# A change to a kernel

A Trainium2 kernel in raw Bass. Each change is traced through the code before it is run; then its result is given, and at the end why.

## The inputs

From the reference program:

~~~python
kernel_name = 'mk_decoder_preln_d4_seqx_r8_38d19d'
~~~

The reference program's inputs, by name, type and shape:

~~~text
x: float32 [32, 64, 256]
ctx_2048: float32 [32, 64, 256]
mask_Bx1xSxS_fk0: float32 [32, 1, 64, 64]
L0_attn_Wq: float32 [256, 256]
L0_attn_bq: float32 [256]
L0_attn_Wk: float32 [256, 256]
L0_attn_bk: float32 [256]
L0_attn_Wv: float32 [256, 256]
L0_attn_bv: float32 [256]
L0_attn_Wo: float32 [256, 256]
L0_attn_bo: float32 [256]
L0_xattn_w: float32 [256]
L0_xattn_u: float32 [256]
L0_ffn_w_gate: float32 [1024, 256]
L0_ffn_w_up: float32 [1024, 256]
L0_ffn_w_down: float32 [256, 1024]
L1_attn_wq: float32 [256, 256]
L1_attn_wk: float32 [256, 64]
L1_attn_wv: float32 [256, 64]
L1_attn_wo: float32 [256, 256]
L1_xattn_Wq: float32 [256, 256]
L1_xattn_Wg: float32 [256, 256]
L1_xattn_bg: float32 [256]
L1_xattn_Wkv: float32 [512, 256]
L1_xattn_Wo: float32 [256, 256]
L1_ffn_w1: float32 [704, 256]
L1_ffn_w2: float32 [704, 256]
L1_ffn_w3: float32 [256, 704]
L2_attn_Win: float32 [1024, 256]
L2_attn_Wconv: float32 [512, 1, 4]
L2_attn_bconv: float32 [512]
L2_attn_Wx: float32 [160, 512]
L2_attn_Wdt: float32 [512, 128]
L2_attn_bdt: float32 [512]
L2_attn_Wout: float32 [256, 512]
L2_attn_A_log: float32 [512, 16]
L2_attn_D: float32 [512]
L2_xattn_Wq: float32 [256, 256]
L2_xattn_Wk: float32 [256, 256]
L2_xattn_Wv: float32 [256, 256]
L2_xattn_Wo: float32 [256, 256]
L2_xattn_gate: float32 [1, 32, 1, 1]
L2_ffn_gate_W_packed: int32 [2048, 128]
L2_ffn_gate_scales: float32 [2048, 8]
L2_ffn_up_W_packed: int32 [2048, 128]
L2_ffn_up_scales: float32 [2048, 8]
L2_ffn_down_W_packed: int32 [256, 1024]
L2_ffn_down_scales: float32 [256, 64]
L3_attn_Wqkv: float32 [8192, 256]
L3_attn_Wz: float32 [4096, 256]
L3_attn_Wb: float32 [32, 256]
L3_attn_Wa: float32 [32, 256]
L3_attn_conv_w: float32 [8192, 4]
L3_attn_dt_bias: float32 [32]
L3_attn_A_log: float32 [32]
L3_attn_norm_w: float32 [128]
L3_attn_Wout: float32 [256, 4096]
L3_xattn_decay: float32 []
L3_xattn_W_in: float32 [256, 256]
L3_xattn_b_in: float32 [256]
L3_xattn_W_out: float32 [256, 256]
L3_xattn_b_out: float32 [256]
L3_xattn_gamma: float32 [256]
L3_xattn_beta: float32 [256]
L3_ffn_gate_w: float32 [256, 32]
L3_ffn_wg: float32 [32, 256, 96]
L3_ffn_wu: float32 [32, 256, 96]
L3_ffn_wd: float32 [32, 96, 256]
L3_ffn_sg: float32 [256, 192]
L3_ffn_su: float32 [256, 192]
L3_ffn_sd: float32 [192, 256]
~~~

## The kernel

This version passes the check below. Parts that the changes do not touch are left out, as marked.

~~~python
from contextlib import ExitStack
import numpy as np
import concourse.bass as bass
from concourse import mybir
F32 = mybir.dt.float32
BF16 = mybir.dt.bfloat16
I32 = mybir.dt.int32
ALU = mybir.AluOpType
ACT = mybir.ActivationFunctionType
AX = mybir.AxisListType
P = 128
B, S, D = 32, 64, 256
TOK = B * S
NT = TOK // P
BPT = P // S
DC = D // P
CH = 512
NCH = TOK // CH
TPC = CH // P
# ... lines 20 to 33 left out
    def sb(self, name, shape, dt=F32):
        return self.ctx.enter_context(self.nc.sbuf_tensor(f"{self.tag}_{name}", shape, dt))
    def ps(self, name, shape, dt=F32):
        return self.ctx.enter_context(self.nc.psum_tensor(f"{self.tag}_{name}", shape, dt))
    def sem(self, *names):
        s = [self.ctx.enter_context(self.nc.semaphore(f"{self.tag}_{n}")) for n in names]
        self.ctx.callback(self.zero, s)
        return s[0] if len(s) == 1 else s
# ... lines 42 to 44 left out
            def _(sp):
                for sem in sems:
                    sp.sem_clear(sem)
# ... lines 48 to 55 left out
        xv = x.rearrange("(t b) s d -> (b s) t d", b=BPT)
# ... lines 57 to 59 left out
            def _(sp):
                sp.dma_start(g.ident[:, :], ident).then_inc(x_loaded, 16)
                sp.dma_start(g.X[:, :, :], xv).then_inc(x_loaded, 16)
                sp.sem_inc(cx_free, 1)
                with nc.sync.Fori(0, NCH) as i:
                    sp.wait_ge(cx_free, 1)
                    sp.sem_inc(cx_free, -1)
                    sp.dma_start(cx[:, :, :], cv[:, bass.ds(i * TPC, TPC), :]).then_inc(cx_loaded, 16)
            @block.tensor
            def _(pe):
                pe.wait_ge(x_loaded, 32)
                pe.sem_inc(t_free, 1)
                with nc.tensor.Fori(0, NCH) as i:
                    pe.wait_ge(cx_loaded, 16)
                    pe.sem_inc(cx_loaded, -16)
                    pe.wait_ge(t_free, 1)
                    pe.sem_inc(t_free, -1)
                    for c in range(DC):
                        for j in range(TPC):
                            mm = pe.transpose(pt[c][:, j * P:(j + 1) * P], cx[:, j, c * P:(c + 1) * P], g.ident[:, :])
                    mm.then_inc(t_ready, 1)
            @block.scalar
            def _(act):
                with nc.scalar.Fori(0, NCH) as i:
                    act.wait_ge(t_ready, 1)
                    act.sem_inc(t_ready, -1)
                    act.sem_inc(cx_free, 1)
                    act.activation(g.CT[:, 0, bass.ds(i * CH, CH)], pt[0][:, :], ACT.Copy)
                    act.activation(g.CT[:, 1, bass.ds(i * CH, CH)], pt[1][:, :], ACT.Copy).then_inc(t_free, 1)
            @block.gpsimd
            def _(pool):
                pool.memset(g.ones[:, :], 1.0)
                pool.memset(g.eps[:, :], LN_EPS)
# ... lines 93 to 163 left out
            def _(pe):
                for i in range(NCH if turned else 0):
                    pe.wait_ge(xd_ready, i + 1)
                    pe.wait_ge(xa_ready, i + 1)
                    for c in range(DC):
                        for j in range(TPC):
                            src = g.XN[:, i * TPC + j, c * P:(c + 1) * P] if step == 1 else g.XN[:, i * TPC + j, c::2]
                            mm = pe.transpose(pt[:, i, c, j * P:(j + 1) * P], src, g.ident[:, :])
                        mm.then_inc(t0_ready if c == 0 else t1_ready, 1)
def attention(nc, g, tag, w, hd, scale, rope=False, bias=False, mask_dram=None, gate=None):
    H = D // hd
    R = 32 // hd
    PP = R // 2
    SW = DC * R * S
# ... lines 178 to 191 left out
        cs = s.sb("cs", [P, 2, S])
# ... lines 193 to 198 left out
        t1 = s.sb("t1", [P, 4, P])
        t2 = s.sb("t2", [P, 4, P])
# ... lines 201 to 229 left out
        def take(eng, sem, n=1):
# ... lines 231 to 243 left out
            def _(sp):
                for dst, name in consts:
                    sp.dma_start(dst[tuple(slice(None) for _ in dst.shape)], w[name]).then_inc(w_loaded, 16)
                if mask_dram is not None:
                    sp.dma_start(mall[:, :, :], mask_dram.rearrange("(t b) o q k -> (b o q) t k", b=BPT)).then_inc(w_loaded, 16)
# ... lines 249 to 317 left out
                def turn(par, rd, after_rotary=False):
                    if rope and after_rotary:
                        take(pe, rot_free)
                    if rd >= 2:
                        take(pe, pt_copied)
                    sp4 = sc[par][:, :, :].rearrange("p r (h k) -> p (r h) k", k=S)
                    for n in range(4):
                        pr = n * NRD + rd
                        mm = pe.transpose(ptr[:, rd % 2, n * P:(n + 1) * P],
                                          sp4[:, 2 * pr:2 * pr + 2, :].rearrange("p h k -> p (h k)"), g.ident[:, :])
                    mm.then_inc(pt_ready, 1)
# ... lines 329 to 624 left out
        wu = s.sb("wu", [P, 2, DC])
        ws, om, op, no, a2, e2, e1, tv, yT = [s.sb(n, [P, TOK]) for n in
                                              ("ws", "om", "op", "no", "a2", "e2", "e1", "tv", "yT")]
# ... lines 628 to 634 left out
            def _(sp):
                sp.dma_start(wu[:, :, :], a["wkv_wu"]).then_inc(loaded, 16)
# ... lines 637 to 685 left out
            def _(act):
                for c in range(DC):
                    act.wait_ge(pre_ready, 1)
                    act.sem_inc(pre_ready, -1)
                    act.activation(a2[:, :], a2[:, :], ACT.Exp)
                    act.activation(e2[:, :], e2[:, :], ACT.Exp).then_inc(exp_ready, 1)
                    act.wait_ge(pre_ready, 1)
                    act.sem_inc(pre_ready, -1)
                    act.activation(e1[:, :], e1[:, :], ACT.Exp)
                    act.activation(no[:, :], no[:, :], ACT.Exp).then_inc(exp_ready, 1)
            @block.tensor
            def _(pe):
                for c in range(DC):
                    pe.wait_ge(yT_ready, 1)
                    pe.sem_inc(yT_ready, -1)
                    for n in range(NCH):
                        for j in range(TPC):
                            t0 = (n * TPC + j) * P
                            mm = pe.transpose(pt[:, n, j * P:(j + 1) * P], yT[:, t0:t0 + P], g.ident[:, :])
                        mm.then_inc(t_ready, 1)
def bit_ffn(nc, g, tag, wg_d, wu_d, wd_d, hidden, add_eps):
    HP = -(-hidden // (2 * P)) * 2 * P
    HC, HW = HP // P, HP // 2
# ... lines 709 to 731 left out
        pg = s.ps("pg", [P, 2, 512])
        pu = s.ps("pu", [P, 2, 512])
        ph = s.ps("ph", [P, HP], BF16)
        px = s.ps("px", [P, D], BF16)
        py = s.ps("py", [P, D])
        pw = s.ps("pw", [P, 4])
        w_loaded = [s.sem(f"w{k}_loaded") for k in range(3)]
# ... lines 739 to 754 left out
            def _(sp):
                for k, d in enumerate((wg_d, wu_d, wd_d)):
                    sp.dma_start(wf[k][:, :], d.rearrange("p a b -> p (a b)")).then_inc(w_loaded[k], 16)
# ... lines 758 to 900 left out
                def down(t):
                    pe.wait_ge(hqT_ready, t + 1)
                    if t == 0:
                        pe.wait_ge(wq_ready, 3)
                    else:
                        pe.wait_ge(y_added, t)
                    for c in range(HC):
                        mm = pe.matmul(py[:, :], hqT[t % 2][:, c * P:(c + 1) * P], wq[2][:, c * D:(c + 1) * D], start=c == 0,
                                       stop=c == HC - 1)
                    mm.then_inc(y_ready, 1)
# ... lines 911 to 934 left out
def l1_xattn(nc, g, a):
    layer_norm(nc, g, "1x")
    EPS = 1e-6
    with ExitStack() as ctx:
        s = Scope(nc, ctx, "lin")
        wq, wg, wo = [s.sb(n, [P, DC, D]) for n in ("wq", "wg", "wo")]
# ... lines 941 to 956 left out
        py = s.ps("py", [P, 2, D])
# ... lines 958 to 964 left out
        JOBS = [("Q", 0), ("Q", 1), ("G", 0), ("G", 1), ("K", 0), ("K", 1), ("K", 2), ("K", 3)]
        turn = {(n, j): n * len(JOBS) + i for n in range(NCH) for i, j in enumerate(JOBS)}
        def feature(n, j):
            return n * 6 + (j[1] if j[0] == "Q" else 2 + j[1])
        with nc.Block() as block:
            @block.sync
            def _(sp):
                for dst, n in loads:
                    sp.dma_start(dst[tuple(slice(None) for _ in dst.shape)], a[n]).then_inc(w_loaded, 16)
            @block.gpsimd
            def _(pool):
                for k in range(3):
                    last = pool.memset(vb[k][:, :, P:2 * P], 1.0)
                last.then_inc(ones_ready, 1)
            @block.tensor
            def _(pe):
                pe.wait_ge(w_loaded, nl)
                def job(n, kind, c):
                    i = turn[n, (kind, c)]
                    bank = pr[i % 3]
                    if i >= 3:
                        pe.wait_ge(pr_free[i % 3], i // 3)
                    for kc in range(DC):
                        if kind == "K":
                            t0 = (n * TPC + c) * P
# ... lines 990 to 1018 left out
                def project(n, h):
# ... lines 1020 to 1023 left out
                    for k in range(2):
                        t0 = (2 * h + k) * P
# ... lines 1026 to 1056 left out
            def _(act):
# ... lines 1058 to 1060 left out
                def job(n, kind, c):
                    i = turn[n, (kind, c)]
                    bank = pr[i % 3]
# ... lines 1064 to 1104 left out
            def _(dve):
                dve.wait_ge(w_loaded, nl)
                dve.tensor_scalar(bg[:, :], bg[:, :], -1.0, None, ALU.mult).then_inc(bg_ready, 1)
                def features(n, kind, c):
                    f = feature(n, (kind, c))
                    w = CH if kind == "Q" else D
                    dst = qT[n % 2][:, c, :] if kind == "Q" else kk[(n * TPC + c) % 3][:, :]
                    dve.wait_ge(fe_ready, f + 1)
                    dve.scalar_tensor_tensor(dst, fe[f % 3][:, 0:w], 1.0, fr[f % 3][:, 0:w], ALU.min, ALU.add).then_inc(f_ready, 1)
                def mask(n, j):
                    dve.wait_ge(ks_ready, n * TPC + j + 1)
                    for b in range(BPT):
                        last = dve.tensor_tensor(kvm[:, j, b, :, :].rearrange("p c (w d) -> p (c w) d", w=2),
# ... lines 1118 to 1163 left out
def l2_attn(nc, g, a):
    layer_norm(nc, g, "2a")
    DI, N, K, R = 512, 16, 4, 128
    IC = DI // P
    NQ = TOK // CH
    NB, NUB, NHC = 4, 3, 8
    NU = NQ * IC * N
    with ExitStack() as ctx:
# ... lines 1172 to 1195 left out
        py = s.ps("py", [P, 2, CH])
# ... lines 1197 to 1199 left out
        (w_loaded, a_exp, pp0_free, pp1_free, raw_ready, tap_ready, conv_ready, hs_ready, z_ready, x_ready, dtin_ready,
         bc_ready, bc_stored, d_ready, sp_ready, m_ready, dt_ready, da_ready, ub_ready, scan_done,
         hc_ready, hp_ready, add_done, skip_done, zs_ready, yz_ready, o_ready) = s.sem(
# ... lines 1203 to 1206 left out
        bcn_loaded = [s.sem(f"bcn{k}_loaded") for k in range(NB)]
# ... lines 1208 to 1224 left out
        turn = {key: i for i, key in enumerate(order)}
        def bank(q, j):
# ... lines 1227 to 1260 left out
        with nc.Block() as block:
            @block.sync
            def _(sp):
                for dst, n in loads:
                    sp.dma_start(dst[tuple(slice(None) for _ in dst.shape)], a[n]).then_inc(w_loaded, 16)
# ... lines 1266 to 1270 left out
                for i in range(NU // 2):
# ... lines 1272 to 1276 left out
                    if i >= NB:
                        last = 2 * (i - NB) + 1
                        sp.wait_ge(ub_ready, last + 1)
                        sp.wait_ge(hc_ready, dve_count[last])
                        if pool_count[last]:
                            sp.wait_ge(hp_ready, pool_count[last])
                    sp.dma_start(bcn[i % NB][:, :, :], bct[q % 2][n:n + 1, :, :].broadcast_to([P, 2, CH])).then_inc(bcn_loaded[i % NB], 16)
            @block.tensor
            def _(pe):
                pe.wait_ge(w_loaded, nl)
                def job(q, j):
# ... lines 1288 to 1294 left out
                    if kind in "HZ":
                        oc = c if kind == "H" else IC + c
                        for kc in range(DC):
                            mm = pe.matmul(out, win[:, kc, oc * P:(oc + 1) * P], xt[:, kc, :], start=kc == 0, stop=kc == DC - 1)
                        mm.then_inc(raw_ready if kind == "H" else z_ready, 1)
                    elif kind == "X":
                        pe.wait_ge(hs_ready, IC * (q + 1))
                        cs = slice(0, R) if c == 0 else slice(R, R + 2 * N)
# ... lines 1303 to 1316 left out
                def unit(u):
                    k, n, cc = split(u)
                    if pooled(u):
                        pe.wait_ge(hp_ready, pool_count[u])
                        src = hp[(pool_count[u] - 1) % 2]
                    else:
                        pe.wait_ge(hc_ready, dve_count[u])
                        src = hc[(dve_count[u] - 1) % NHC]
# ... lines 1325 to 1327 left out
                    pe.matmul(py[:, turn_ % 2, :], g.ident[:, :], src[:, :], start=n == 0, stop=n == N - 1).then_inc(add_done, 1)
                schedule(job, unit, lambda t: None, {})
            @block.scalar
            def _(act):
                act.preload_act_table_set("natural_log_exp_and_others")
                act.wait_ge(w_loaded, nl)
                act.activation(al[:, :, :], al[:, :, :], ACT.Exp).then_inc(a_exp, 1)
                def job(q, j):
                    kind, c = j
                    if kind == "H":
                        out, free, uses = bank(q, j)
                        act.wait_ge(raw_ready, q * IC + c + 1)
                        act.activation(acc[:, c, :], out, ACT.Copy, scale=tap(K - 1, c)).then_inc(tap_ready, 1)
                    elif kind == "S":
# ... lines 1342 to 1344 left out
                        if q < NQ:
                            if q >= 2:
                                act.wait_ge(skip_done, IC * (q - 1))
                            for k in range(IC):
                                act.wait_ge(conv_ready, q * IC + k + 1)
                                act.activation(hs[q % 2][:, k, :], acc[:, k, :], ACT.Silu, bias=tap(K, k)).then_inc(hs_ready, 1)
                        act.preload_act_table_set("natural_log_exp_and_others")
                    elif kind == "X":
                        out, free, uses = bank(q, j)
                        act.wait_ge(x_ready, 2 * q + c + 1)
                        if c == 0:
                            act.activation(dtin[:, :], out, ACT.Copy).then_inc(dtin_ready, 1)
                        else:
                            if q:
                                act.wait_ge(bc_stored, 32 * q)
                            act.activation(bcs[:, :], out[0:2 * N, :], ACT.Copy).then_inc(bc_ready, 1)
                        act.drain().then_inc(free, 1)
                    elif kind == "D":
# ... lines 1363 to 1368 left out
                        act.activation(sa[:, c % 2, :], sa[:, c % 2, :], ACT.Ln, bias=g.ones[:, 0:1]).then_inc(sp_ready, 1)
                    elif kind == "Z":
                        out, free, uses = bank(q, j)
                        act.wait_ge(z_ready, q * IC + c + 1)
                        if q >= 2:
                            act.wait_ge(yz_ready, IC * (q - 1))
                        act.activation(zs[q % 2][:, c, :], out, ACT.Copy).then_inc(free, 1)
                        if c == IC - 1:
                            act.drain()
                def unit(u):
# ... lines 1379 to 1386 left out
                    act.activation(nb(da[:, u % 2, :])[:, :, 1:S], nb(dt[q % 2][:, c, :])[:, :, 1:S], ACT.Exp,
                                   scale=al[:, n, c:c + 1]).then_inc(da_ready, 1)
                schedule(job, unit, lambda t: None, {"H": 5, "X": 4, "D": 6, "Z": 5})
# ... lines 1390 to 1426 left out
            def _(dve):
                dve.wait_ge(w_loaded, nl)
# ... lines 1429 to 1433 left out
                def job(q, j):
                    kind, c = j
                    if kind == "H":
                        out, free, uses = bank(q, j)
                        dve.wait_ge(tap_ready, q * IC + c + 1)
                        dst, src = nb(acc[:, c, :]), nb(out)
                        for k in range(1, K):
                            dve.scalar_tensor_tensor(dst[:, :, k:S], src[:, :, 0:S - k], tap(K - 1 - k, c), dst[:, :, k:S], ALU.mult, ALU.add)
                            last = dve.drain()
                        last.then_inc(conv_ready, 1)
                        dve.sem_inc(free, 1)
                    elif kind == "D":
                        out, free, uses = bank(q, j)
# ... lines 1447 to 1450 left out
                    elif kind == "O":
                        out, free, uses = bank(q, j)
                        dve.wait_ge(o_ready, 2 * q + c + 1)
                        x0 = q * TPC + 2 * c
                        xv = g.X[:, x0:x0 + 2, :]
                        dve.tensor_tensor(xv, xv, out.rearrange("p (k d) -> p k d", d=D), ALU.add).then_inc(free, 1)
                def skip(t):
                    q, c = t // IC, t % IC
                    dve.wait_ge(add_done, (t // 2 * N + N - 1) * 2 + t % 2 + 1)
                    dve.scalar_tensor_tensor(yy[:, c, :], hs[q % 2][:, c, :], tap(K + 3, c), py[:, t % 2, :], ALU.mult, ALU.add).then_inc(skip_done, 1)
                def unit(u):
                    i = u // 2
                    dve.wait_ge(da_ready, u + 1)
                    dve.wait_ge(ub_ready, u + 1)
                    if pooled(u):
                        m = pool_count[u] - 1
                        if m >= 2:
                            dve.wait_ge(hp_ready, m - 1)
                        dve.tensor_tensor_scan(hb[m % 2][:, :], da[:, u % 2, :], ub[u % NUB][:, :], 0.0, ALU.mult, ALU.add).then_inc(scan_done, 1)
                    else:
                        m = dve_count[u] - 1
                        if m >= 2:
                            dve.wait_ge(hc_ready, m - 1)
                        dve.tensor_tensor_scan(ph[:, m % 2, :], da[:, u % 2, :], ub[u % NUB][:, :], 0.0, ALU.mult, ALU.add).then_inc(scan_done, 1)
                        if m >= NHC:
                            dve.wait_ge(add_done, by_dve[m - NHC] + 1)
                        dve.wait_ge(scan_done, u + 1)
                        dve.tensor_tensor(hc[m % NHC][:, :], ph[:, m % 2, :], bcn[i % NB][:, 1, :], ALU.mult).then_inc(hc_ready, 1)
# ... lines 1479 to 1600 stand in the diff
    NS = TPC * 2
    NL = 6
    HB = S // 2
    NSTEP = NKH * NCH
    WC = DC * 4 * P
    OZ, OT = WC, WC + DC * 2 * P
    WALL = OT + 4 * K
    with ExitStack() as ctx:
        s = Scope(nc, ctx, "dn")
        wab = s.sb("wab", [P, DC, 2 * H])
        rw = s.sb("rw", [P, 2, H])
        nw = s.sb("nw", [P, 4])
        msk = s.sb("msk", [P, 2, S])
        small = s.sb("small", [P, NL, HB])
        lt = s.sb("lt", [P, P])
        gg = s.sb("gg", [P, NT, H])
        bt = s.sb("bt", [P, NT, H])
        w = [s.sb(f"w{k}", [P, WALL]) for k in range(2)]
        wo = [s.sb(f"wo{k}", [P, 2, D]) for k in range(2)]
        XB = [s.sb(f"XB{k}", [P, 2, NS * HB]) for k in range(2)]
        XF = s.sb("XF", [P, NS, S])
# ... lines 1622 to 1649 left out
        bA, bB, bC, bD = [s.ps(f"b{n}", [P, CH]) for n in "ABCD"]
        pm = s.ps("pm", [P, 2, CH])
        po = s.ps("po", [P, 2, CH])
        (
            c_loaded, ab_ready, pre_ready, dn_ready, gg_ready, w0_loaded, w1_loaded, w_free, wo0_loaded, wo1_loaded, wo_free, wo_ready,
            p_ready, tap_ready, conv_ready, raw_free, silu_ready, zp_ready, zs_done, gm_ready, e_ready, ee_ready,
            vt_ready, vv_done, g_ready, ssq_ready, tq_done, ssk_ready, c_ready, eb_ready, kp_ready, bt_ready,
            mb_ready, turn_ready, xx_ready, z_ready, zz_ready, px_ready, upd_ready, mp_ready, mt_ready,
            o_ready, osq_ready, oss_ready, f_ready, cn_ready, ct_ready, cT_ready, y_ready, y_added
        ) = s.sem(
            "c_loaded", "ab_ready", "pre_ready", "dn_ready", "gg_ready", "w0_loaded", "w1_loaded", "w_free", "wo0_loaded",
            "wo1_loaded", "wo_free", "wo_ready", "p_ready", "tap_ready", "conv_ready", "raw_free", "silu_ready", "zp_ready", "zs_done", "gm_ready",
            "e_ready", "ee_ready", "vt_ready", "vv_done", "g_ready", "ssq_ready", "tq_done", "ssk_ready", "c_ready",
            "eb_ready", "kp_ready", "bt_ready", "mb_ready", "turn_ready", "xx_ready", "z_ready", "zz_ready",
            "px_ready", "upd_ready", "mp_ready", "mt_ready", "o_ready", "osq_ready", "oss_ready", "f_ready",
            "cn_ready", "ct_ready", "cT_ready", "y_ready", "y_added")
        w_loaded, wo_loaded = [w0_loaded, w1_loaded], [wo0_loaded, wo1_loaded]
# ... lines 1667 to 1677 left out
        def take(eng, sem, n=1):
            eng.wait_ge(sem, n)
            eng.sem_inc(sem, -n)
        def schedule(eng, step):
            step(0, 0)
            step(1, 0)
            with eng.Fori(0, 7) as a8:
# ... lines 1685 to 1688 left out
        with nc.Block() as block:
            @block.sync
            def _(sp):
                for dst, n in loads:
                    sp.dma_start(dst[tuple(slice(None) for _ in dst.shape)], a[n]).then_inc(c_loaded, 16)
                sp.sem_inc(w_free, 2)
                sp.sem_inc(wo_free, 2)
                with nc.sync.Fori(0, NKH // 2) as kh2:
                    for u in range(2):
                        row = a["dn_w"][bass.ds(kh2 * 2 + u, 1), :, :]
                        take(sp, w_free)
                        sp.dma_start(w[u][:, :], row[:, :, 0:WALL].rearrange("a p n -> (a p) n")).then_inc(w_loaded[u], 16)
                        take(sp, wo_free)
                        sp.dma_start(flat(wo[u][:, :, :]), row[:, :, WALL:WALL + 2 * D].rearrange("a p n -> (a p) n")).then_inc(wo_loaded[u], 16)
            @block.tensor
            def _(pe):
                pe.wait_ge(c_loaded, nl)
                for t in range(NT):
                    for kc in range(DC):
                        mm = pe.matmul(po[:, t // 8, (t % 8) * 2 * H:(t % 8 + 1) * 2 * H], g.XT[:, kc, t * P:(t + 1) * P],
# ... lines 1709 to 1727 left out
                def gate(i, half, bank):
                    wz = w[i // NCH % 2][:, OZ:OT].rearrange("p (c n) -> p c n", c=DC)
                    take(pe, raw_free)
                    for j in range(2):
                        t0 = (i % NCH * TPC + half * 2 + j) * P
# ... lines 1733 to 1747 left out
                def level_z(m, l):
# ... lines 1749 to 1762 left out
                    mm.then_inc(z_ready, 1)
# ... lines 1764 to 1778 left out
                def step(i, _):
# ... lines 1780 to 1827 left out
                    if new:
                        take(pe, silu_ready, 2)
                        for j in range(TPC):
                            for b in range(BPT):
                                t0 = j * P + b * S
                                mm = pe.matmul(bD[b * S:(b + 1) * S, j * P:(j + 1) * P], cv[:, 0, t0:t0 + S],
                                               cv[:, 0:2, t0:t0 + S], start=True, stop=True, tile_position=(0, b * S))
                        mm.then_inc(g_ready, 1)
# ... lines 1836 to 1842 left out
                    if old:
# ... lines 1844 to 1850 left out
                        mm.then_inc(y_ready, 1)
# ... lines 1852 to 1869 left out
            def _(act):
# ... lines 1871 to 1881 left out
                def tap(i, gi, bank):
                    take(act, p_ready)
                    act.activation(acc[:, gi, :], bank[:, :], ACT.Copy,
                                   scale=w[i // NCH % 2][:, OT + gi * K + K - 1:OT + gi * K + K]).then_inc(tap_ready, 1)
# ... lines 1886 to 1957 left out
            def _(pool):
                pool.wait_ge(c_loaded, nl)
                take(pool, gg_ready)
                def decays(i, kh0):
                    kh, q = i // NCH + kh0, i % NCH
                    for h in range(2):
                        last = pool.tensor_tensor(gm[i % 2][:, h::2, :],
# ... lines 1965 to 1990 left out
            def _(dve):
# ... lines 1992 to 2006 left out
                def conv(i, gi, bank):
                    take(dve, tap_ready)
                    dst, src = slots(acc[:, gi, :]), slots(bank[:, :])
# ... lines 2010 to 2017 left out
                def update(m, l):
# ... lines 2019 to 2030 left out
                    for b in range(BPT):
                        low = slice(b * S + HB, (b + 1) * S)
                        last = dve.tensor_copy(XF[low, :, 0:HB], halves(pm[low, 1, 0:NS * HB]))
                    last.then_inc(upd_ready, 1)
                def step(i, kh0):
# ... lines 2036 to 2058 left out
                    if old:
                        take(dve, f_ready)
                        for n in range(NS):
                            last = dve.scalar_tensor_tensor(cn[:, n, :], heads(po[:, :, :])[:, n, :], fo[:, n:n + 1],
# ... lines 2063 to 2104 left out
                    if old:
                        take(dve, y_ready)
                        xv = g.X[:, o % NCH * TPC:(o % NCH + 1) * TPC, :]
# ... lines 2108 to 2134 left out
        py = s.ps("py", [P, D])
        loaded, dexp, p_ready, xi_ready, xi_free, mr_ready, y_ready, mv_ready, rs_ready = s.sem(
            "loaded", "dexp", "p_ready", "xi_ready", "xi_free", "mr_ready", "y_ready", "mv_ready", "rs_ready")
# ... lines 2138 to 2140 left out
            def _(sp):
                for dst, n in loads:
                    sp.dma_start(dst[tuple(slice(None) for _ in dst.shape)], a[n]).then_inc(loaded, 16)
# ... lines 2144 to 2227 left out
def l3_ffn(nc, g, a):
# ... lines 2229 to 2231 left out
    G = 26
    NCB, LAG = 6, 2
    with ExitStack() as ctx:
# ... lines 2235 to 2244 left out
        si = [s.sb(f"si{k}", [P, CH]) for k in range(2)]
        hh = [s.sb(f"hh{k}", [P, CH]) for k in range(3)]
        hw = [s.sb(f"hw{k}", [P, CH]) for k in range(3)]
        rows_ = nc.dram_tensor("moe_rows", [E, TOK], F32, kind="Internal").ap()
        pg = s.ps("pg", [P, 2, CH])
        pu = s.ps("pu", [P, 2, CH])
        py = s.ps("py", [P, TPC, CH])
# ... lines 2252 to 2255 left out
        w_loaded = [s.sem(f"w{k}_loaded") for k in range(G)]
        cb_loaded = [s.sem(f"cb{k}_loaded") for k in range(NCB)]
        M = NCH * G
        def parts(k):
            cuts = sorted({k * P, (k + 1) * P, *(f for f in range(SH, SH + E * F + 1, F) if k * P < f < (k + 1) * P)})
            return [(x - k * P, y - k * P, (x - SH) // F if SH <= x < SH + E * F else None) for x, y in zip(cuts, cuts[1:])]
# ... lines 2262 to 2271 left out
            def _(sp):
                sp.dma_start(gw[:, :, :], a["moe_gate"]).then_inc(c_loaded, 16)
                for k in range(G):
                    sp.dma_start(w[:, k, :], a["moe_w"][k, :, :]).then_inc(w_loaded[k], 16)
                sp.wait_ge(cT_ready, NCH)
                sp.dma_start(rows_, cwT[:, :]).then_inc(rows_stored, 16)
                sp.wait_ge(rows_stored, 16)
                for j, (n, k) in enumerate(loads):
                    if j >= NCB:
                        sp.wait_ge(cb_free, j - NCB + 1)
                    for lo, hi, e in parts(k):
                        src = a["moe_one"] if e is None else rows_[e:e + 1, n * CH:(n + 1) * CH]
                        sp.dma_start(cb[j % NCB][lo:hi, :], src.broadcast_to([hi - lo, CH])).then_inc(cb_loaded[j % NCB], 16)
            @block.tensor
            def _(pe):
                pe.wait_ge(c_loaded, 16)
                for t in range(NT):
                    for kc in range(DC):
                        mm = pe.matmul(py[:, 0, t * E:(t + 1) * E], g.XT[:, kc, t * P:(t + 1) * P], gw[:, kc, :], start=kc == 0,
                                       stop=kc == DC - 1)
                mm.then_inc(sc_ready, 1)
                def gate_up(m):
                    n, k = divmod(m, G)
                    if n == 0:
                        pe.wait_ge(w_loaded[k], 16)
                    if m >= 2:
                        pe.wait_ge(hh_ready, m - 1)
                    for half, dst, done in ((0, pg, g_ready), (1, pu, u_ready)):
                        for kc in range(DC):
                            at = (kc * 2 + half) * P
                            mm = pe.matmul(dst[:, m % 2, :], w[:, k, at:at + P], g.XT[:, kc, n * CH:(n + 1) * CH],
                                           start=kc == 0, stop=kc == DC - 1)
                        mm.then_inc(done, 1)
                def down(m):
                    n, k = divmod(m, G)
                    if weighted[k]:
                        pe.wait_ge(hw_ready, slot[n, k] + 1)
                        h = hw[m % 3]
                    else:
                        pe.wait_ge(hh_ready, m + 1)
                        h = hh[m % 3]
                    if k == 0:
                        pe.wait_ge(y_free, n + 1)
                    for j in range(TPC):
                        mm = pe.matmul(py[:, j, 0:D], h[:, j * P:(j + 1) * P], w[:, k, DC * 2 * P:], start=k == 0, stop=k == G - 1)
                    mm.then_inc(y_ready, 1)
                def turn():
                    pe.wait_ge(cw_ready, 1)
                    for n in range(NCH):
                        for j in range(TPC):
                            mm = pe.transpose(py[0:E, n, j * P:(j + 1) * P], cw[:, n * TPC + j, :], g.ident[:, :])
                        mm.then_inc(ct_ready, 1)
                for m in range(M + LAG):
                    if m < M:
                        gate_up(m)
                    if m == 1:
                        turn()
                    if m >= LAG:
                        down(m - LAG)
# ... lines 2331 to 2350 left out
            def _(pool):
                for j, (n, k) in enumerate(loads):
                    m = n * G + k
                    pool.wait_ge(hh_ready, m + 1)
                    pool.wait_ge(cb_loaded[j % NCB], want[n, k])
                    if m >= 3:
                        pool.wait_ge(y_ready, m - 2)
                    pool.tensor_tensor(hw[m % 3][:, :], hh[m % 3][:, :], cb[j % NCB][:, :], ALU.mult).then_inc(hw_ready, 1)
                    pool.drain().then_inc(cb_free, 1)
# ... lines 2360 to 2410 left out
        g.X = s.sb("X", [P, NT, D])
        g.XN = s.sb("XN", [P, NT, D])
        g.XT = s.sb("XT", [P, DC, TOK])
        g.CT = s.sb("CT", [P, DC, TOK])
        g.ident = s.sb("ident", [P, P])
# ... lines 2416 to 2424 left out
            def _(sp):
                sp.dma_start(out.rearrange("(t b) s d -> (b s) t d", b=BPT), g.X[:, :, :]).then_inc(stored, 16)
                sp.wait_ge(stored, 16)
# ... lines 2428 to 2450 left out
def more_layout(a, i):
# ... lines 2452 to 2496 left out
    F, G = 96, 26
    over = G * P - 2 * F - 32 * F
    join = lambda routed, shared: np.pad(np.concatenate([shared, routed.transpose(1, 0, 2).reshape(D, -1)], 1), ((0, 0), (0, over)))
    wg, wu = (join(i[f"L3_ffn_w{n}"], i[f"L3_ffn_s{n}"]).reshape(DC, P, G, P) for n in "gu")
    wd = np.pad(np.concatenate([i["L3_ffn_sd"], i["L3_ffn_wd"].reshape(-1, D)], 0), ((0, over), (0, 0))).reshape(G, P, D)
# ... lines 2502 to 2538 left out
~~~

## The check

Each version is built for the chip and then run in the instruction-level simulator with its race detector on. The run must end, and the outputs must be finite and agree with the reference within bounds. A version can fail by a data race, a semaphore race, a deadlock, NaN or inf, wrong values, a read of memory that it has not written, or a refusal by the build. The simulator fills memory that was never written with NaN and refuses most reads of bytes that still belong to an earlier tile. The race detector takes semaphore waits and drains, with what follows from them, as order. Queue order serves between TensorE's matmuls and transposes, except in the row-tile case below; on another engine it does not order a compute instruction's write after an earlier compute instruction's read, whatever the distance. It also counts as data races, when nothing orders them, two engines on one PSUM bank and 32-partition quadrant, reads included; two matmuls from different row tiles of one tiling mode into one bank and quadrant; and two Pool instructions in which different Q7 cores both read or both write the same 16 partitions, the cores being counted from each operand's start partition. A wait on an engine's compute instruction covers its earlier compute instructions. Most reads of SBUF or PSUM bytes last written under another tensor's name are refused, padding included.

## Change 1, to the kernel above

~~~diff
--- before.py
+++ after.py
@@ -1479,122 +1479,175 @@
                 schedule(job, unit, skip, {"H": 5, "D": 4, "O": 4})
 def l2_ffn(nc, g, a):
     layer_norm(nc, g, "2f", step=2)
-    H = 2048
-    HC = H // P
+    H, BW, NW, NIT = 2048, 256, 3, 3
+    NBLK = H // BW
+    W1 = 2 * NW * BW
     with ExitStack() as ctx:
         s = Scope(nc, ctx, "nv")
-        wg = s.sb("wg", [P, 2, H])
-        wu = s.sb("wu", [P, 2, H])
-        wd = s.sb("wd", [P, 2, H])
-        pk = s.sb("pk", [P, H], I32)
-        scl = s.sb("scl", [P, H])
-        mi = s.sb("mi", [P, H], I32)
-        si = s.sb("si", [P, H], I32)
-        t1 = s.sb("t1", [P, H])
-        t2 = s.sb("t2", [P, H])
-        sgn = s.sb("sgn", [P, H])
+        w = s.sb("w", [P, NBLK, 2, NW, BW])
+        pk = [s.sb(f"pk{k}", [P, NW, BW], I32) for k in range(2)]
+        scl = [s.sb(f"scl{k}", [P, NW, BW]) for k in range(2)]
+        mi = s.sb("mi", [P, 2, NW, BW], I32)
+        si = s.sb("si", [P, 2, NW, BW], I32)
+        t1 = s.sb("t1", [P, W1])
+        t2 = s.sb("t2", [P, W1])
+        sgn = s.sb("sgn", [P, 2, NW, BW])
+        cst = s.sb("cst", [P, 3])
         sq = [s.sb(f"sq{k}", [P, CH]) for k in range(2)]
-        it = [s.sb(f"it{k}", [P, CH]) for k in range(2)]
+        it = [s.sb(f"it{k}", [P, CH]) for k in range(NIT)]
+        yT = [s.sb(f"yT{k}", [P, DC, CH]) for k in range(2)]
         pg = s.ps("pg", [P, 2, CH])
         pu = s.ps("pu", [P, 2, CH])
-        py = s.ps("py", [P, TPC, 512])
-        (w_loaded, w_free, w_ready, g_ready, u_ready, sq_ready, z_ready, th_ready, it_ready, it_free, y_ready, y_free) = s.sem(
-            "w_loaded", "w_free", "w_ready", "g_ready", "u_ready", "sq_ready", "z_ready", "th_ready", "it_ready",
-            "it_free", "y_ready", "y_free")
+        py = s.ps("py", [P, 2, DC, CH])
+        (pk0_loaded, pk1_loaded, code_ready, cst_ready, part_ready, sum_ready, w_ready, g_ready, u_ready, sq_ready, z_ready, th_ready,
+         done, sum_done, yt_ready, tt_ready) = s.sem(
+            "pk0_loaded", "pk1_loaded", "code_ready", "cst_ready", "part_ready", "sum_ready", "w_ready", "g_ready", "u_ready", "sq_ready",
+            "z_ready", "th_ready", "done", "sum_done", "yt_ready", "tt_ready")
+        pk_loaded = [pk0_loaded, pk1_loaded]
+        items = []
+        for h in range(2):
+            items += [("U", h, b, i, n) for b in range(NBLK) for i in range(2) for n in range(2)]
+            items += [("T", h, i) for i in range(2)]
+        units = [k for k, x in enumerate(items) if x[0] == "U"]
+        before = [sum(u < k for u in units) for k in range(len(items) + 1)]
+        turns = [k - before[k] for k in range(len(items) + 1)]
+        flat3 = lambda t: t.rearrange("p a b c -> p (a b c)")
         with nc.Block() as block:
             @block.sync
             def _(sp):
-                for n in ("g", "u", "d"):
-                    sp.wait_ge(w_free, 1)
-                    sp.sem_inc(w_free, -1)
-                    sp.dma_start(pk[:, :], a[f"nv_{n}_packed"]).then_inc(w_loaded, 16)
-                    sp.dma_start(scl[:, :], a[f"nv_{n}_scales"]).then_inc(w_loaded, 16)
-            @block.vector
-            def _(dve):
-                dve.sem_inc(w_free, 1)
-                for w in (wg, wu, wd):
-                    dve.wait_ge(w_loaded, 32)
-                    dve.sem_inc(w_loaded, -32)
-                    for nib in range(2):
-                        dve.tensor_scalar(mi[:, :], pk[:, :], 4 * nib, 7, ALU.arith_shift_right, ALU.bitwise_and)
-                        dve.tensor_scalar(si[:, :], pk[:, :], 4 * nib + 3, 1, ALU.arith_shift_right, ALU.bitwise_and)
-                        dve.drain()
-                        dve.tensor_scalar(t1[:, :], mi[:, :], -4.0, 0.0, ALU.add, ALU.max)
-                        dve.tensor_scalar(t2[:, :], mi[:, :], -6.0, 0.0, ALU.add, ALU.max)
-                        dve.drain()
-                        dve.scalar_tensor_tensor(t2[:, :], t1[:, :], 0.5, t2[:, :], ALU.mult, ALU.add)
-                        dve.tensor_scalar(sgn[:, :], si[:, :], -2.0, 1.0, ALU.mult, ALU.add)
-                        dve.drain()
-                        dve.scalar_tensor_tensor(t2[:, :], mi[:, :], 0.5, t2[:, :], ALU.mult, ALU.add)
-                        dve.tensor_tensor(sgn[:, :], sgn[:, :], scl[:, :], ALU.mult)
-                        dve.drain()
-                        last = dve.tensor_tensor(w[:, nib, :], t2[:, :], sgn[:, :], ALU.mult)
-                        dve.drain()
-                    if w is wd:
-                        last = dve.drain().then_inc(w_ready, 1)
-                    else:
-                        dve.sem_inc(w_free, 1)
-                with nc.vector.Fori(0, NCH) as i:
-                    for n in range(HC):
-                        q = n % 2
-                        dve.wait_ge(sq_ready, 1)
-                        dve.sem_inc(sq_ready, -1)
-                        dve.tensor_scalar(sq[q][:, :], sq[q][:, :], 0.044715, 1.0, ALU.mult, ALU.add)
-                        dve.drain()
-                        dve.tensor_tensor(sq[q][:, :], sq[q][:, :], pg[:, q, :], ALU.mult).then_inc(z_ready, 1)
-                        dve.wait_ge(th_ready, 1)
-                        dve.sem_inc(th_ready, -1)
-                        dve.wait_ge(it_free, 1)
-                        dve.sem_inc(it_free, -1)
-                        dve.scalar_tensor_tensor(sq[q][:, :], sq[q][:, :], 1.0, pg[:, q, :], ALU.add, ALU.mult)
-                        dve.wait_ge(u_ready, 1)
-                        dve.sem_inc(u_ready, -1)
-                        dve.drain()
-                        dve.scalar_tensor_tensor(it[q][:, :], sq[q][:, :], 0.5, pu[:, q, :], ALU.mult, ALU.mult).then_inc(it_ready, 1)
-                    dve.wait_ge(y_ready, 1)
-                    dve.sem_inc(y_ready, -1)
-                    dve.sem_inc(it_free, 1)
-                    xv = g.X[:, bass.ds(i * TPC, TPC), :]
-                    dve.tensor_tensor(xv, xv, py[:, :, 0:D], ALU.add).then_inc(y_free, 1)
+                for b in range(NBLK):
+                    if b >= 2:
+                        sp.wait_ge(sum_ready, b - 1)
+                    for k, n in enumerate("gud"):
+                        sp.dma_start(pk[b % 2][:, k, :], a[f"nv_{n}_packed"][:, b * BW:(b + 1) * BW]).then_inc(pk_loaded[b % 2], 16)
+                        sp.dma_start(scl[b % 2][:, k, :], a[f"nv_{n}_scales"][:, b * BW:(b + 1) * BW]).then_inc(pk_loaded[b % 2], 16)
+            @block.tensor
+            def _(pe):
+                def gate_up(k, b, t0, n):
+                    for c, dst, ready in ((0, pg, g_ready), (1, pu, u_ready)):
+                        for kc in range(DC):
+                            mm = pe.matmul(dst[:, k % 2, :], w[:, b, kc, c, n:BW:2], g.XT[:, kc, t0:t0 + CH], start=kc == 0, stop=kc == DC - 1)
+                        mm.then_inc(ready, 1)
+                def down(k):
+                    _, h, b, i, n = items[k]
+                    if h and b == 0 and n == 0:
+                        pe.wait_ge(yt_ready, i + 1)
+                    src = it[before[k] % NIT]
+                    for oc in range(DC):
+                        mm = pe.matmul(py[:, i, oc, :], w[:, b, n, 2, oc * P:(oc + 1) * P], src[:, :], start=b == 0 and n == 0,
+                                       stop=b == NBLK - 1 and n == 1)
+                    mm.then_inc(sum_done, 1)
+                def turn(k):
+                    _, h, i = items[k]
+                    pe.wait_ge(yt_ready, 2 * h + i + 1)
+                    for half, bank in ((0, pg), (1, pu)):
+                        for j in range(2):
+                            for oc in range(DC):
+                                t0 = (2 * half + j) * P
+                                mm = pe.transpose(bank[:, k % 2, j * D + oc * P:j * D + (oc + 1) * P], yT[i][:, oc, t0:t0 + P], g.ident[:, :])
+                    mm.then_inc(tt_ready, 1)
+                for k in range(len(items) + 2):
+                    if k >= 2:
+                        pe.wait_ge(done, k - 1)
+                    if k < len(items) and items[k][0] == "U":
+                        _, h, b, i, n = items[k]
+                        if h == 0 and i == 0 and n == 0:
+                            pe.wait_ge(w_ready, b + 1)
+                        gate_up(k, b, (2 * h + i) * CH, n)
+                    if k >= 2 and items[k - 2][0] == "U":
+                        down(k - 2)
+                    if k < len(items) and items[k][0] == "T":
+                        turn(k)
             @block.scalar
             def _(act):
                 act.preload_act_table_set("exp_and_others")
-                with nc.scalar.Fori(0, NCH) as i:
-                    for n in range(HC):
-                        q = n % 2
-                        act.wait_ge(g_ready, 1)
-                        act.sem_inc(g_ready, -1)
-                        act.activation(sq[q][:, :], pg[:, q, :], ACT.Square).then_inc(sq_ready, 1)
-                        act.wait_ge(z_ready, 1)
-                        act.sem_inc(z_ready, -1)
-                        act.activation(sq[q][:, :], sq[q][:, :], ACT.Tanh, scale=0.7978845608028654).then_inc(th_ready, 1)
-            @block.tensor
-            def _(pe):
-                pe.wait_ge(w_ready, 1)
-                pe.sem_inc(w_ready, -1)
-                pe.sem_inc(it_free, 2)
-                pe.sem_inc(y_free, 1)
-                with nc.tensor.Fori(0, NCH) as i:
-                    for n in range(HC + 1):
-                        q = n % 2
-                        if n < HC:
-                            cs = slice(2 * P * (n // 2) + n % 2, 2 * P * (n // 2 + 1), 2)
-                            for w, dst, done in ((wg, pg, g_ready), (wu, pu, u_ready)):
-                                for kc in range(DC):
-                                    mm = pe.matmul(dst[:, q, :], w[:, kc, cs], g.XT[:, kc, bass.ds(i * CH, CH)], start=kc == 0,
-                                                   stop=kc == DC - 1)
-                                mm.then_inc(done, 1)
-                        if n >= 1:
-                            m = n - 1
-                            pe.wait_ge(it_ready, 1)
-                            pe.sem_inc(it_ready, -1)
-                            if m == 0:
-                                pe.wait_ge(y_free, 1)
-                                pe.sem_inc(y_free, -1)
-                            for j in range(TPC):
-                                mm = pe.matmul(py[:, j, 0:D], it[m % 2][:, j * P:(j + 1) * P],
-                                               wd[:, m % 2, (m // 2) * D:(m // 2 + 1) * D], start=m == 0, stop=m == HC - 1)
-                            mm.then_inc(y_ready if m == HC - 1 else it_free, 1)
+                def parts(b):
+                    if b == 0:
+                        act.wait_ge(cst_ready, 1)
+                    act.wait_ge(code_ready, b + 1)
+                    if b:
+                        act.wait_ge(w_ready, b)
+                    act.activation(t1[:, :], flat3(mi[:, :, :, :]), ACT.Relu, bias=cst[:, 0:1], scale=0.5)
+                    act.activation(t2[:, :], flat3(mi[:, :, :, :]), ACT.Relu, bias=cst[:, 1:2])
+                    act.activation(flat3(sgn[:, :, :, :]), flat3(si[:, :, :, :]), ACT.Identity, bias=cst[:, 2:3], scale=-2.0)
+                    act.drain().then_inc(part_ready, 1)
+                parts(0)
+                for k, x in enumerate(items):
+                    if x[0] == "U":
+                        m = before[k] + 1
+                        act.wait_ge(g_ready, m)
+                        act.activation(sq[k % 2][:, :], pg[:, k % 2, :], ACT.Square).then_inc(sq_ready, 1)
+                        act.wait_ge(z_ready, m)
+                        act.activation(sq[k % 2][:, :], sq[k % 2][:, :], ACT.Tanh, scale=0.7978845608028654).then_inc(th_ready, 1)
+                        _, h, b, i, n = x
+                        if h == 0 and i == 0 and n == 0 and b + 1 < NBLK:
+                            parts(b + 1)
+                    else:
+                        _, h, i = x
+                        act.wait_ge(sum_done, before[k] - 2 * (1 - i))
+                        act.activation(yT[i][:, :, :], py[:, i, :, :], ACT.Copy).then_inc(yt_ready, 1)
+            @block.gpsimd
+            def _(pool):
+                for b in range(NBLK):
+                    pool.wait_ge(part_ready, b + 1)
+                    pool.tensor_tensor(t1[:, :], t1[:, :], t2[:, :], ALU.add)
+                    for nib in range(2):
+                        last = pool.tensor_tensor(sgn[:, nib, :, :], sgn[:, nib, :, :], scl[b % 2][:, :, :], ALU.mult)
+                    pool.drain().then_inc(sum_ready, 1)
+            @block.vector
+            def _(dve):
+                for c, v in enumerate((-2.0, -6.0, 1.0)):
+                    dve.memset(cst[:, c:c + 1], v)
+                dve.drain().then_inc(cst_ready, 1)
+                def codes(b):
+                    dve.wait_ge(pk_loaded[b % 2], 2 * NW * 16 * (b // 2 + 1))
+                    if b:
+                        dve.wait_ge(w_ready, b)
+                    src = pk[b % 2][:, :, :]
+                    for nib in range(2):
+                        dve.tensor_scalar(mi[:, nib, :, :], src, 4 * nib, 7, ALU.arith_shift_right, ALU.bitwise_and)
+                        dve.tensor_scalar(si[:, nib, :, :], src, 4 * nib + 3, 1, ALU.arith_shift_right, ALU.bitwise_and)
+                    dve.drain().then_inc(code_ready, 1)
+                def weights(b):
+                    dve.wait_ge(sum_ready, b + 1)
+                    dve.scalar_tensor_tensor(t1[:, :], flat3(mi[:, :, :, :]), 0.5, t1[:, :], ALU.mult, ALU.add)
+                    dve.drain()
+                    dve.tensor_tensor(flat3(w[:, b, :, :, :]), t1[:, :], flat3(sgn[:, :, :, :]), ALU.mult).then_inc(w_ready, 1)
+                def inner(k):
+                    q = k % 2
+                    dve.wait_ge(sq_ready, before[k] + 1)
+                    dve.tensor_scalar(sq[q][:, :], sq[q][:, :], 0.044715, 1.0, ALU.mult, ALU.add)
+                    dve.drain()
+                    dve.tensor_tensor(sq[q][:, :], sq[q][:, :], pg[:, q, :], ALU.mult).then_inc(z_ready, 1)
+                def outer(k):
+                    q, m = k % 2, before[k]
+                    dve.wait_ge(th_ready, m + 1)
+                    dve.scalar_tensor_tensor(sq[q][:, :], sq[q][:, :], 1.0, pg[:, q, :], ALU.add, ALU.mult)
+                    dve.wait_ge(u_ready, m + 1)
+                    if m >= NIT:
+                        dve.wait_ge(sum_done, m - NIT + 1)
+                    dve.drain()
+                    dve.scalar_tensor_tensor(it[m % NIT][:, :], sq[q][:, :], 0.5, pu[:, q, :], ALU.mult, ALU.mult).then_inc(done, 1)
+                codes(0)
+                weights(0)
+                for k, x in enumerate(items):
+                    if x[0] == "U":
+                        _, h, b, i, n = x
+                        inner(k)
+                        if h == 0 and b + 1 < NBLK:
+                            if (i, n) == (0, 0):
+                                codes(b + 1)
+                            if (i, n) == (1, 1):
+                                weights(b + 1)
+                        outer(k)
+                    else:
+                        _, h, i = x
+                        dve.wait_ge(tt_ready, turns[k] + 1)
+                        for half, bank in ((0, pg), (1, pu)):
+                            t0 = (2 * h + i) * TPC + 2 * half
+                            xv = g.X[:, t0:t0 + 2, :]
+                            last = dve.tensor_tensor(xv, xv, bank[:, k % 2, :].rearrange("p (j d) -> p j d", d=D), ALU.add)
+                        last.then_inc(done, 1)
 def l3_attn(nc, g, a):
     layer_norm(nc, g, "3a")
     NKH, K, H = 16, 4, 32
~~~

### Trace

1. The diff, hunk by hunk.
   - Constants: HC goes; BW=256, NW=3, NIT=3, NBLK=8 and W1=1536 come.
   - SBUF: one `w` [P,8,2,3,256] replaces wg/wu/wd. pk and scl become pairs. mi/si/sgn are 4-D, t1/t2 are W1 wide. cst, a third `it` and a yT pair are new.
   - PSUM: py becomes [P,2,DC,CH].
   - Semaphores: 16 replace 12, none decremented. `items`, `before` and `turns` drive unrolled loops.
   - Sync: six DMAs per block. Tensor: gate_up, down, turn. Scalar: parts, Square/Tanh, yT copy. Pool: sums and scaling. Vector: codes, weights, inner, outer, residual add.

2. Space. New SBUF bytes per partition: w 49152; pk, scl, mi, si, t1, t2, sgn and it are 6144 each, 49152 together; sq 4096; yT 8192; cst 12. The sum is 110604. The old sum was 49152 + 57344 + 4096 + 4096 = 114688, so the scope shrinks. PSUM: pg 2 banks, pu 2, py 2·2·2 KiB = 4; eight in all, the whole PSUM and the same as before. The unpacked names and the strings both number 16.

3. Layout. Old weights were `w[:, kc, cs]` with cs starting at 256·(n//2)+n%2, step 2; the new `w[:, b, kc, c, n:BW:2]` is the same set with b=n//2. The old wd slice `wd[:, m % 2, (m // 2) * D:...]` becomes `w[:, b, n, 2, ...]`, and "gud" puts d at index 2. `mi[:, nib, :, :]` and `pk[..][:, :, :]` are both [P,3,256]. Nibble, matrix and column order agree through flat3.

4. Arithmetic. `Relu, bias=cst[:, 0:1], scale=0.5` with cst0=-2 gives max(0.5·mi-2, 0), which is 0.5·max(mi-4,0). The second gives max(mi-6,0). Pool adds them and DVE adds 0.5·mi: the old magnitude. Identity gives 1-2·si; Pool multiplies by scl for both nibbles as before. The Trainium skill's ScalarE page names relu and identity as filler in every table set, so the loaded set serves them. Inputs are int32 from SBUF and the outputs fp32. The skill does not single out int32 input for ACTIVATE; DVE already converted the same int32 data, and this leaves a small doubt only.

5. Block loads. Block b goes to slot b%2 with 6·16=96 on that slot's semaphore; codes(b) waits 96·(b//2+1): 96, 96, 192, ... 384. Can b=2's increments fill b=0's wait? SP waits `sum_ready, b - 1` = 1 first, which follows codes(0) through code_ready, part_ready and sum_ready. pk[0] was read by codes(0) and scl[0] by Pool, whose drain raises sum_ready. Both the count and the overwrite close there.

6. Dequantisation buffers, b=0 then b=1. codes(0) drains into code_ready=1; parts(0) waits it and cst_ready, drains into part_ready=1; Pool drains into sum_ready=1; weights(0) updates t1, drains, writes w block 0, w_ready=1. codes(1) waits `w_ready, b`=1: mi readers (ACT via part/sum, DVE weights) and si readers are past. parts(1) waits code_ready=2 and w_ready=1: t1, t2 and sgn readers (Pool, DVE) are past. In Pool the three instructions touch t1/t2 and disjoint sgn halves, all from partition 0, so each core keeps its own partitions. No open access remains.

7. Could ACT and DVE lock each other at item 4b? ACT: Square, wait z_ready, Tanh, then parts(b+1) waiting code_ready b+2. DVE: inner gives z_ready, then codes(b+1), then outer waits th_ready. codes needs the load, which needs sum_ready b, already met. At item 4b+3 DVE waits sum_ready b+2, fed by ACT parts at item 4b and Pool. PE step 4b+4 waits done 4b+3 and w_ready b+2, the latter raised before outer(4b+3). For the final block `b + 1 < NBLK` stops all three producers alike. No cycle.

8. Gate banks and sq. PE step k waits done k-1, so items 0..k-2 are finished before bank k%2 is rewritten. ACT's Square at item k waits g_ready before[k]+1, raised after that same wait, so sq[k%2] has been read by outer(k-2). inner drains between its two sq writes; outer drains between writing sq and reading it. pg reads by ACT then DVE on one bank are chained by sq_ready; Tanh touches no PSUM. PE works on the other parity meanwhile.

9. `it` with three slots. outer for unit m≥3 waits sum_done m-2, so unit m-3's down is complete. Unit 3: needs down(0), at PE step 2, which needs done 1. Across the turn: unit 33 is item 35 and needs unit 30, done at step 32. Unit 32 is item 34 and needs unit 29, step 31. Both steps precede the turn at which PE could wait for them. down(k-2) reads the slot after done k-1, which covers outer(k-2).

10. The turn in half 0. Items 28..31 end block 7; T items are 32 and 33.
   - ACT at 32 waits sum_done 32-2=30: units 28 and 29 close i=0, down(29) at step 31. It reads py[0] in two banks while PE writes py[1] in the other two.
   - Step 32: done≥31, down(30), then turn(32) after yt_ready 1, into pg[0]/pu[0], last used by item 30.
   - ACT at 33 waits 32, raised by down(31) at step 33 ahead of turn(33), which waits yt_ready 2. Bank 1 belonged to item 31, done≥32.
   - DVE at 32 waits tt_ready turns[32]+1=1, at 33 waits 2.
   The ordering holds and down is issued ahead of the blocking turn each time.

11. Resumption. Step 34 waits done 33, so DVE has read pg[0]/pu[0]; `last.then_inc(done, 1)` also covers the first add. down(34) at step 36 restarts py[0] with start after yt_ready 1; down(36) restarts py[1] after yt_ready 2. Half 1 ends with T at 66 and 67: ACT waits 62 and 64, yt_ready 3 and 4, tt_ready 3 and 4. yT is rewritten after sum_done 62, which lies after turn(33) on PE. Steps 68 and 69 only wait done 67 and 68, both reached.

12. Accumulation. Each py[:, i, oc, :] is its own bank, so the four interleaved groups never share a zero region; start occurs once per bank per half. down yields output channels × 512 tokens. turn sends token block (2·half+j) and channel block oc to column j·D+oc·P, and DVE adds to X rows (2h+i)·4+2·half+j. Transposes packed in a bank do not accumulate, so the shared zero region is harmless.

13. Legality. Each matmul writes one 512-column fp32 bank, stationary 128 columns. Pool operands are all SBUF. DVE takes at most one PSUM input per instruction. The ACT copy reads two adjacent banks, 1024 elements. cst is written and drained before ACT's first use. The definition of Scope.zero and layer_norm's body is left out and not relied on further.

14. Weighing: no fault is found. The riskiest new access is the reuse of py and the gate banks around the turn, closed by `pe.wait_ge(yt_ready, i + 1)` and `pe.wait_ge(done, k - 1)`. The remaining doubt is the builder's handling of int32 into ACTIVATE. The forecast is a pass.

Verdict before the run: it passes the check (chance of passing: 89 in 100).

### Result

The version passed the check. It also gave the right result on a Trainium2 chip.

## Why change 1 passed

A near version failed with a semaphore race:

~~~text
SemaphoreRace: DVE (I-17455) waits for semaphore $209 nv_pk_loaded >= 96, which can be met by SP (I-16537) (incremented it to 16), SP (I-16538) (incremented it to 32), SP (I-16539) (incremented it to 48), SP (I-16540) (incremented it to 64), SP (I-16541) (incremented it to 80), SP (I-16542) (incremented it to 96) and also by SP (I-16543) (incremented it to 112), SP (I-16544) (incremented it to 128), SP (I-16545) (incremented it to 144), SP (I-16546) (incremented it to 160), SP (I-16547) (incremented it to 176), SP (I-16548) (incremented it to 192): on hardware the wait may pass after either.
~~~

From that version to this one:

~~~diff
--- before.py
+++ after.py
@@ -1500,8 +1500,9 @@
         pu = s.ps("pu", [P, 2, CH])
         py = s.ps("py", [P, 2, DC, CH])
-        (pk_loaded, code_ready, cst_ready, part_ready, sum_ready, w_ready, g_ready, u_ready, sq_ready, z_ready, th_ready,
+        (pk0_loaded, pk1_loaded, code_ready, cst_ready, part_ready, sum_ready, w_ready, g_ready, u_ready, sq_ready, z_ready, th_ready,
          done, sum_done, yt_ready, tt_ready) = s.sem(
-            "pk_loaded", "code_ready", "cst_ready", "part_ready", "sum_ready", "w_ready", "g_ready", "u_ready", "sq_ready",
+            "pk0_loaded", "pk1_loaded", "code_ready", "cst_ready", "part_ready", "sum_ready", "w_ready", "g_ready", "u_ready", "sq_ready",
             "z_ready", "th_ready", "done", "sum_done", "yt_ready", "tt_ready")
+        pk_loaded = [pk0_loaded, pk1_loaded]
         items = []
         for h in range(2):
@@ -1519,6 +1520,6 @@
                         sp.wait_ge(sum_ready, b - 1)
                     for k, n in enumerate("gud"):
-                        sp.dma_start(pk[b % 2][:, k, :], a[f"nv_{n}_packed"][:, b * BW:(b + 1) * BW]).then_inc(pk_loaded, 16)
-                        sp.dma_start(scl[b % 2][:, k, :], a[f"nv_{n}_scales"][:, b * BW:(b + 1) * BW]).then_inc(pk_loaded, 16)
+                        sp.dma_start(pk[b % 2][:, k, :], a[f"nv_{n}_packed"][:, b * BW:(b + 1) * BW]).then_inc(pk_loaded[b % 2], 16)
+                        sp.dma_start(scl[b % 2][:, k, :], a[f"nv_{n}_scales"][:, b * BW:(b + 1) * BW]).then_inc(pk_loaded[b % 2], 16)
             @block.tensor
             def _(pe):
@@ -1600,5 +1601,5 @@
                 dve.drain().then_inc(cst_ready, 1)
                 def codes(b):
-                    dve.wait_ge(pk_loaded, 2 * NW * 16 * (b + 1))
+                    dve.wait_ge(pk_loaded[b % 2], 2 * NW * 16 * (b // 2 + 1))
                     if b:
                         dve.wait_ge(w_ready, b)
~~~

The weak place is the block loads. SP waits only under `if b >= 2:`, so the six transfers of block 0 and the six of block 1 are in flight together. `.then_inc(pk_loaded[b % 2], 16)` gives each slot its own count, and `dve.wait_ge(pk_loaded[b % 2], 2 * NW * 16 * (b // 2 + 1))` asks block 0 for 96 on a semaphore that only its own six DMAs can have raised by then. Block 2 returns to that semaphore only after `sp.wait_ge(sum_ready, b - 1)`, which follows codes(0) through code_ready, part_ready and sum_ready.

The near version put both blocks on one `pk_loaded`. Its message lists I-16537 to I-16542 (16 to 96) and I-16543 to I-16548 (112 to 192) as increments that can meet `>= 96`. At six DMAs of 16 per block, in SP's order, those are blocks 0 and 1.

The rule behind the message, for DMA increments such as these: an increment that a wait did not count must be ordered after that wait or after the increments that it counted, and block 1's were ordered after neither. The Trainium skill's DMA page gives the same hazard: DMAs in flight on a shared semaphore can fill each other's count, and it asks for one semaphore per in-flight slot. Block 1's engine increments could thus release codes(0) before all of block 0 has landed; that harm was not run.

The trace in hindsight. The forecast was right. Step 5 decided it: 96 per block on each slot's own semaphore, targets 96, 96, 192 up to 384, and block 2 held behind sum_ready 1. Recounted, these numbers stand too: 110604 against 114688 bytes, eight PSUM banks, sum_done 30, 32, 62 and 64, and the final waits on done 67 and 68. Step 4 left open whether ACTIVATE may read int32; the build, the simulator run and the separate chip run settle it for these operands. Step 13 set aside `Scope.zero` and layer_norm's body, which are left out; the pass shows no fault from them.

To carry over. When a load is double-buffered and two blocks' DMAs can be in flight together, check that each slot has its own semaphore, that the increments of a slot's next load are ordered after the wait on its earlier count or after the increments which that wait counted, and that the load's writes are ordered after the slot's last read.
